# A change to a kernel

A Trainium2 kernel in raw Bass. Each change is traced through the code before it is run; then its result is given, and at the end why.

## The inputs

From the reference program:

~~~python
kernel_name = 'mk_gnn_ffn_d1_gnn_r8_7fe556'
~~~

The reference program's inputs, by name, type and shape:

~~~text
x: float32 [6250, 512]
src: int32 [106250]
dst: int32 [106250]
L0_gnn_W_self: float32 [512, 512]
L0_gnn_b_self: float32 [512]
L0_gnn_W_neigh: float32 [512, 512]
L0_gnn_gamma: float32 [512]
L0_gnn_beta: float32 [512]
L0_gnn_alpha: float32 []
L0_ffn_w_gate: float32 [1408, 512]
L0_ffn_w_up: float32 [1408, 512]
L0_ffn_w_down: float32 [512, 1408]
~~~

## The kernel

This version passes the check below. Parts that the changes do not touch are left out, as marked.

~~~python
from contextlib import ExitStack
import numpy as np
import concourse.bass as bass
from concourse import mybir
ALU = mybir.AluOpType
ACT = mybir.ActivationFunctionType
F32 = mybir.dt.float32
F16 = mybir.dt.float16
I32 = mybir.dt.int32
AX = mybir.AxisListType
RMAX = bass.bass_isa.ReduceOp.max
P = 128
EPS = 1e-5
XSCALE = 1024.0
RSQRT_GUESS = float(0x5F1FFFF9 - (1 << 31))
RSQRT_FIRST, RSQRT_GAIN = 2.38924456, 0.703952253
EXPONENT_BITS = 0x7F800000
TWICE_BIAS_BITS = float(0x7F000000)
STEPS = 18
SHARED = STEPS // 2
TICKS = 18
BIG = float(1 << 17)
FAR = 20000.0
def after(eng, s, n):
    if n > 0:
        eng.wait_ge(s, n)
def build(nc, x, src, dst, W_self, b_self, W_neigh, gamma, beta, alpha, w_gate, w_up, w_down, out):
    N, D = x.shape
    E = src.shape[0]
    FFN = w_gate.shape[0]
    KT = D // P
    FT = FFN // P
    NG = FT * KT
    BLOCKS = -(-N // P)
    LAST = N - (BLOCKS - 1) * P
    PASS = STEPS * P
    EP = 125
    SEG = 17
    EROW = E // EP
    NSEG = EROW // SEG
    assert EP * NSEG * SEG == E
    GROUP = 7
    GROUPS = BLOCKS // GROUP
    assert GROUP * GROUPS == BLOCKS
    SIZE = [1] + [4] * 12
    FIRST = [sum(SIZE[:c]) for c in range(len(SIZE))]
    CHUNKS = len(SIZE)
    assert sum(SIZE) == BLOCKS
    WIDTH = [min(N - f * P, n * P) for f, n in zip(FIRST, SIZE)]
    CHUNK_OF = [c for c in range(CHUNKS) for _ in range(SIZE[c])]
    HELD_X, HELD_Y = 8, KT
    HELD = HELD_X + HELD_Y + FT
    HELD_BLOCKS = [7, 10, 12, 15, 18, 20, 23, 26, 28, 31, 34, 36] + list(range(BLOCKS - FT, BLOCKS))
    assert len(HELD_BLOCKS) == HELD
    NTH_HELD = {b: d for d, b in enumerate(HELD_BLOCKS)}
    LATER = [b for b in range(BLOCKS) if b not in NTH_HELD]
    NTH_LATER = {b: n for n, b in enumerate(LATER)}
    LATER_AT = [3, 6, 9, 12]
    HELD_IN = [6, 5, 4, 4, 4]
    HELD_FIRST = 5
    assert sum(HELD_IN) == HELD and HELD_BLOCKS[0] >= len(HELD_IN) + 2
    HELD_AT = {}
    d = 0
    for t, count in enumerate(HELD_IN):
        quarters = [(d + q // KT, q % KT) for q in range(count * KT)]
        ahead = HELD_FIRST * KT if t == 0 else 0
        HELD_AT[t, -1] = quarters[:ahead]
        rest = quarters[ahead:]
        if t == 1:
            HELD_AT[t, 0], rest = rest[:KT], rest[KT:]
        for n, quarter in enumerate(rest):
            HELD_AT.setdefault((t, 2 + n * 16 // len(rest)), []).append(quarter)
        d += count
    LANES = 6
    FROM_LANES = 5
    GROUPS_OF = {"up": KT, "down": FT, "own": KT, "out": 1}
    XJR, X1R = 2, 12
    sums_left = [(c, kind, i, w) for c in range(CHUNKS)
                 for kind, n in (("up", FT), ("down", 2)) for i in range(n) for w in range(2)]
    own_left = [b for b in LATER if b >= FROM_LANES]
    FSTEPS, BEFORE, in_bank, turn = [], {}, [None] * LANES, 0
    AT = {}
    PACE, EVEN = 38.0, 35.0
    READY_TICKS = {BLOCKS // 5: 20.8, CHUNKS - 1: 16.2}
    pos, own_free, outs_left = 5.12, [0] * (FROM_LANES + XJR - 1) + [5.6], []
    while sums_left or outs_left or any(in_bank):
        turn += 1
        for bank_of in range(LANES):
            if turn < bank_of:
                continue
            held_sums, g = in_bank[bank_of] or (None, 0)
            if held_sums is None or g == GROUPS_OF[held_sums[1]]:
                in_bank[bank_of] = None
                if held_sums == (CHUNKS - 1, "down", 1, 1):
                    outs_left += range(FIRST[-1], BLOCKS)
                own_at = max(own_left[0] - 0.75, own_free[NTH_LATER[own_left[0]]]) if own_left else 2 * BLOCKS
                if outs_left:
                    b = outs_left.pop(0)
                    job = (CHUNK_OF[b], "out", b, 0)
                elif own_at <= pos:
                    b = own_left.pop(0)
                    own_free.append(BLOCKS)
                    job = (CHUNK_OF[b], "own", b, 0)
                elif sums_left:
                    job = sums_left.pop(0)
                else:
# ... lines 107 to 110 left out
            c, kind, i, w = held_sums
            if c and (kind, i, g, w) == ("up", 0, 0, 0):
                pos = max(pos, FIRST[c] + SIZE[c] + 1 + READY_TICKS.get(c, 19.2) / TICKS, 7.1)
            t, k = int(pos), int((pos - int(pos)) * TICKS)
            AT.setdefault((t, k), []).append(len(FSTEPS))
# ... lines 116 to 121 left out
    SID = {key[:5]: s for s, key in enumerate(FSTEPS)}
    NSTEPS = len(FSTEPS)
    TAKES = {}
# ... lines 125 to 127 left out
    for t in range(2, BLOCKS + 2):
        c = CHUNK_OF[t - 2]
        ups_of = [[at for at, steps in AT.items() for s in steps if FSTEPS[s][0] == n and FSTEPS[s][1] == "up"] for n in (c - 2, c)]
        assert c < 2 or max(ups_of[0]) < (t, 12), (t, max(ups_of[0]))
        assert min(ups_of[1]) >= ((t + 1, 1) if t < BLOCKS + 1 else (t, 16)), (t, min(ups_of[1]))
    SLOT_OF = {s: t for (t, k), steps in AT.items() for s in steps}
    def norm_tick(t):
        return 7 if t < BLOCKS + 1 else 4
    AGG_AT = [[] for _ in range(TICKS)]
    for j in range(STEPS):
        AGG_AT[2 + j * (TICKS - 2) // STEPS].append(j)
    def is_last(kind, g):
        return kind == "own" or g == GROUPS_OF[kind] - 1
    BY_VECTOR, NTH = {}, {}
# ... lines 142 to 148 left out
    HIGH_AT = {SID[c, "up", f, KT - 1, 1] + 3: (c, f) for c in range(CHUNKS) for f in range(FT)}
    ends = [SID[c, "up", f, KT - 1, 1] for c in range(CHUNKS) for f in range(FT)]
    LOW_AT = {a + min(6, b - a - 1): divmod(u, FT) for u, (a, b) in enumerate(zip(ends, ends[2:] + [NSTEPS + 6] * 2))}
    DN_NTH = {key: n + 1 for n, key in enumerate(sorted(
# ... lines 153 to 156 left out
    LAST_DOWN = [max(SID[c, "down", i, FT - 1, w] for i in range(2) for w in range(2)) for c in range(CHUNKS)]
    assert len(HIGH_AT) == len(LOW_AT) == CHUNKS * FT and max(LOW_AT) < NSTEPS
    assert all(b - a > 3 for a, b in zip(ends, ends[2:]))
    AT_OF = {s: at for at, steps in AT.items() for s in steps}
    for (c, g), s in TAKES.items():
        assert s > max(low for low, of in LOW_AT.items() if of == (c, g))
    for s, (c, f) in HIGH_AT.items():
        assert not c or s >= max(SID[c - 1, "down", i, f, w] for i in range(2) for w in range(2))
    assert all(AT_OF[s] < (i, 15) and AT_OF[s] > (i - 1, 1)
               for s, (c, kind, i, g, w, bank_of) in enumerate(FSTEPS) if kind == "own")
    TURN_AT, ADD_TICK = {}, {}
# ... lines 168 to 176 left out
    OUT_SID = {i: s for s, (c, kind, i, g, w, bank_of) in enumerate(FSTEPS) if kind == "out"}
    assert list(OUT_SID) == list(range(FIRST[-1], BLOCKS))
    ADD_AT = {}
# ... lines 180 to 182 left out
    SLOTS = max(AT)[0] + 1
    def last_use_of_x1T(c):
        return max(SID[c, "up", i, KT - 1, w] for i in range(FT) for w in range(2)) + 1
    def last_use_of_hT(c, f):
        return max(SID[c, "down", i, f, w] for i in range(2) for w in range(2)) + 1
    RANGES_FROM = 9
    LOAD_AHEAD = 19
    TILE_AT, TURN_TILE_AT = {}, {}
# ... lines 191 to 194 left out
        for _ in range(count):
# ... lines 196 to 198 left out
    TILE_BLOCK = {n: at for at, tiles in TILE_AT.items() for n in tiles}
    PIECES = [(0, 0, 16), (0, 16, 28), (0, 28, NG)] + [(1, lo, min(lo + 8, NG)) for lo in range(0, NG, 8)] + [
        (2, FT * i, FT * i + FT) for i in range(KT)]
    PIECE_AT = {}
# ... lines 203 to 207 left out
    table = nc.dram_tensor("node_table", (BLOCKS * P, 2 * D), F16, kind="Internal").ap()
    own_rows = nc.dram_tensor("own_rows", ((BLOCKS + 1) * P, D), F32, kind="Internal").ap()
    BIAS = BLOCKS * P
    xnt_rows = nc.dram_tensor("xnt_rows", (BLOCKS * P, D), F32, kind="Internal").ap()
    src_pad = nc.dram_tensor("src_pad", (E + PASS,), I32, kind="Internal").ap()
    dst_pad = nc.dram_tensor("dst_pad", (E + PASS,), F32, kind="Internal").ap()
    with ExitStack() as ctx:
        def sb(name, shape, dt):
            return ctx.enter_context(nc.sbuf_tensor(name, shape, dt))
        def bank(name):
            return ctx.enter_context(nc.psum_tensor(name, [P, 512], F32))
        def sem(name):
            return ctx.enter_context(nc.semaphore(name))
        rows = sb("rows", [P, STEPS, 2 * D], F16)
        tern = sb("tern", [P, 3, NG, P], F16)
        x1T = sb("x1T", [P, 2, 2, KT, 512], F16)
# ... lines 224 to 228 left out
        HSR = 3
# ... lines 230 to 241 left out
        zeros = sb("zeros", [P, P], F16)
# ... lines 243 to 281 left out
        XLAST = rows32[:, 2 * GROUP]
# ... lines 283 to 286 left out
        hflat = hT[:, :, :, :].rearrange("p a b c -> p (a b c)")
        x1Tflat = x1T[:, :, :, :, :].rearrange("p a b c d -> p (a b c d)")
        wstage = hflat.bitcast(F32).rearrange("p (g k) -> p g k", g=NG)
        wneigh = acc[:, :, :, :].rearrange("p a b d -> p (a b) d")
# ... lines 291 to 293 left out
        WTR = 3
        wtern = hsxflat[:, 4 * D:7 * D].rearrange("p (n g k) -> p n g k", n=WTR, g=KT)
        work16 = work[:, :, :].rearrange("p a b -> p (a b)").bitcast(F16).rearrange("p (a b) -> p a b", b=2 * D)
        YR = 6
        ystage = [work16[:, i] for i in range(3)] + [hsxflat[:, i * D:(i + 2) * D] for i in (8, 10)] + [x1[:, X1R - 1].bitcast(F16)]
        XTR = 6
        xnT_ring = [tile.rearrange("p (k n) -> p k n", k=KT) for i in range(3) for tile in (work[:, 3 + i], rows32[:, 15 + i])]
        held = [x1Tflat.bitcast(F32)[:, i * D:(i + 1) * D].rearrange("p (k n) -> p k n", k=KT) for i in range(HELD_X)]
        held += [yT[:, i, :].rearrange("p (k n) -> p k n", k=KT) for i in range(HELD_Y)]
        held += [hflat.bitcast(F32)[:, i * D:(i + 1) * D].rearrange("p (k n) -> p k n", k=KT) for i in range(FT)]
        def xb(i):
            return XLAST if i == BLOCKS - 1 else xgroup[(i // GROUP) % 3][:, i % GROUP]
        def xnT(i):
            return held[NTH_HELD[i]] if i in NTH_HELD else xnT_ring[NTH_LATER[i] % XTR]
# ... lines 308 to 312 left out
        YB = LANES
        own_ps = f_ps[LANES - 1]
        t_ps, y_ps = [agg_ps, side_ps], f_ps
        h, t2, neg, x1s = work[:, 0], work[:, 1], work[:, 2], work[:, 3]
        outb = [work[:, i] for i in (4, 5, 1, 2)]
        def nth_out(b):
            return (b % 2, b // 2) if b < BLOCKS - 2 else (2 + b % 2, 0)
        HSDR = 4
        hsd = [acc[:, i // 2, i % 2] for i in range(HSDR)]
        LOADED = [(0, 1), (1, 2), (2, 4), (4, 7)] + [(GROUP * g, GROUP * g + GROUP) for g in range(1, GROUPS)]
        STAT = LOADED
        ld_x = [sem(f"ld_x{g}") for g in range(6)]
        ROWS_R = 14
        ld_row = [sem(f"ld_row{i}") for i in range(ROWS_R)]
        ld_xlast, ld_dst, ld_pads, ld_const, ld_neigh, ld_self = (
            sem(n) for n in ("ld_xlast", "ld_dst", "ld_pads", "ld_const", "ld_neigh", "ld_self"))
        ld_w = [sem(f"ld_w{q}") for q in range(len(PIECES))]
        st_y = [sem(f"st_y{i}") for i in range(YR)]
        st_xt = [sem(f"st_xt{i}") for i in range(XTR)]
        st_bias = sem("st_bias")
        pool_c, pool_w, pool_rng, pool_max, pool_tern = (
            sem(n) for n in ("pool_c", "pool_w", "pool_rng", "pool_max", "pool_tern"))
        v_pro, v_stat, v_wmax, v_osc, v_ylo = (
            sem(n) for n in ("v_pro", "v_stat", "v_wmax", "v_osc", "v_ylo"))
        v_dst, v_rng, v_rngi, v_cmp, v_fmax, v_scl = (
            sem(n) for n in ("v_dst", "v_rng", "v_rngi", "v_cmp", "v_fmax", "v_scl"))
        a_xn, a_xnT, a_yhi, a_abs = (sem(n) for n in ("a_xn", "a_xnT", "a_yhi", "a_abs"))
        p_t0, p_y = (sem(n) for n in ("p_t0", "p_y"))
        ld_tern = [sem(f"ld_tern{i}") for i in range(WTR)]
        ld_x1T = sem("ld_x1T")
        ld_idx = [sem(f"ld_idx{i}") for i in range(2)]
        ld_dv = [sem(f"ld_dv{i}") for i in range(2)]
        ld_own = [sem(f"ld_own{i}") for i in range(HSR)]
        ld_xj = [sem(f"ld_xj{i}") for i in range(XJR)]
        ld_hsd = [sem(f"ld_hsd{i}") for i in range(HSDR)]
        st_hsd = [sem(f"st_hsd{i}") for i in range(HSDR)]
        st_out = [sem(f"st_out{i}") for i in range(4)]
        gathered = [sem(f"gathered{i}") for i in range(SHARED)]
        v_dl, v_hot, v_degs, v_inv, v_h0, v_chain, v_t2, v_xx, v_x1, v_n1, v_lo1, v_hsd, v_own = (
            sem(n) for n in ("v_dl", "v_hot", "v_degs", "v_inv", "v_h0", "v_chain", "v_t2", "v_xx", "v_x1", "v_n1", "v_lo1", "v_hsd",
                             "v_own"))
        p_used, p_deg, p_sd, p_own, p_ff, p_t4 = (
            sem(n) for n in ("p_used", "p_deg", "p_sd", "p_own", "p_ff", "p_t4"))
        a_xx, a_neg, a_x1s, a_hi1, a_scaled, a_silu, a_hi, a_dn = (
            sem(n) for n in ("a_xx", "a_neg", "a_x1s", "a_hi1", "a_scaled", "a_silu", "a_hi", "a_dn"))
        v_scaled, v_h, v_hlo, v_out, v_dn = (sem(n) for n in ("v_scaled", "v_h", "v_hlo", "v_out", "v_dn"))
        o_ld, o_hot, o_rows, o_used, o_agg, o_hs, o_sum, o_st, o_dl, o_inv = (
            sem(n) for n in ("o_ld", "o_hot", "o_rows", "o_used", "o_agg", "o_hs", "o_sum", "o_st", "o_dl", "o_inv"))
        sp_turn, pool_turn = sem("sp_turn"), sem("pool_turn")
        def out_bank(b):
            return f_ps[FSTEPS[OUT_SID[b]][5]] if b in OUT_SID else side_ps
        EARLY = len(HELD_IN)
        def sums(b):
            return f_ps[0] if b < EARLY and b % 2 else agg_ps
        def held_bank(d):
            return f_ps[(2 + d) % 4] if d < HELD_FIRST else f_ps[2 + d % 2]
        def halves(b):
            return hsx[:, (b + 1) % HSR, 0:D].bitcast(F16).rearrange("p (a d) -> p a d", a=2)
        def turned_used(eng, b):
            if b < FROM_LANES:
                eng.wait_ge(p_own, NTH_LATER[b] + 1)
            else:
                eng.wait_ge(p_ff, SID[CHUNK_OF[b], "own", b, KT - 1, 0] + 1)
        def ups(c, f):
            return c * FT + f
        block_ctx = ctx.enter_context(nc.Block())
        @block_ctx.sync
        def _(sp):
            def load_x(g):
                lo, hi = LOADED[g]
                buf = xgroup[(lo // GROUP) % 3][:, lo % GROUP:lo % GROUP + hi - lo]
                sp.dma_start(buf, x[lo * P:hi * P, :].rearrange("(t p) d -> p t d", p=P)).then_inc(ld_x[g], 16)
            def load_block(b):
                sp.wait_ge(a_xn, b - 3 * GROUP + 1)
                if b >= 3 * GROUP + ROWS_R:
                    sp.wait_ge(v_stat, (b - ROWS_R) // GROUP + 4)
                sp.dma_start(xb(b), x[b * P:(b + 1) * P, :]).then_inc(ld_row[(b - 3 * GROUP) % ROWS_R], 16)
            by_tile = [w.rearrange("(i p) (g k) -> p i g k", p=P, k=P) for w in (w_gate, w_up, w_down)]
            def load_piece(q):
                w, lo, hi = PIECES[q]
                if w:
                    sp.wait_ge(v_cmp, (w - 1) * FT + (hi - 1) // KT + 1)
                groups = KT if w < 2 else FT
                sp.dma_start(wstage[:, lo:hi].rearrange("p (i g) k -> p i g k", g=groups),
                             by_tile[w][:, lo // groups:hi // groups]).then_inc(ld_w[q], 16)
# ... lines 398 to 404 left out
            def load_edges(b):
                if b >= 2:
                    for i in range(SHARED):
                        sp.wait_ge(gathered[i], 32 * (b - 1))
                    sp.wait_ge(v_dl, b - 1)
                at = sp.value_load(rangei[0:1, b:b + 1], min_val=0, max_val=E)
                sp.dma_start(idx[:, b % 2, :], src_pad[bass.ds(at, PASS)].rearrange("(p e) -> p e", p=P)).then_inc(
                    ld_idx[b % 2], 16)
                sp.dma_start(dstv[:, b % 2, :], dst_pad[bass.ds(at, PASS)].rearrange("(p e) -> p e", p=P)).then_inc(
                    ld_dv[b % 2], 16)
            def load_once(i):
# ... lines 416 to 419 left out
                if i == 3:
                    sp.dma_start(dst_i, dst.rearrange("(p e) -> p e", p=EP)).then_inc(ld_dst, 16)
                    sp.wait_ge(pool_c, 1)
                    sp.dma_start(XLAST[0:LAST], x[N - LAST:N, :]).then_inc(ld_xlast, 16)
                if i == 4:
# ... lines 425 to 428 left out
                if i == 30:
                    sp.dma_start(gamma_b[:, :], gamma.rearrange("(a d) -> a d", a=1).broadcast_to((P, D))).then_inc(ld_const, 16)
                    sp.dma_start(beta_b[:, :], beta.rearrange("(a d) -> a d", a=1).broadcast_to((P, D))).then_inc(ld_const, 16)
                    sp.dma_start(alpha_c[:, :], alpha.rearrange("(a d) -> a d", a=1).broadcast_to((P, 1))).then_inc(ld_const, 16)
                if i == 32:
                    sp.dma_start(own_rows[BIAS:BIAS + P, :], b_self.rearrange("(a d) -> a d", a=1).broadcast_to((P, D))).then_inc(
                        st_bias, 16)
                if 34 <= i < 34 + KT:
# ... lines 437 to 443 left out
            def store_table(i):
                sp.wait_ge(a_yhi, i + 1)
                sp.wait_ge(v_ylo, i + 1)
                sp.dma_start(table[i * P:(i + 1) * P, :], ystage[i % YR]).then_inc(st_y[i % YR], 16)
            def turn_weights(n):
                w, i = divmod(n, FT)
                sp.wait_ge(pool_tern, n + 1)
                if n == FT:
                    sp.wait_ge(v_rng, 1)
                sp.dma_start_transpose(tern[:, w, i * KT:(i + 1) * KT, :], wtern[:, n % WTR].rearrange("p g k -> p (g k)")).then_inc(
                    ld_tern[n % WTR], 16)
            def store_turned(i):
                n = NTH_LATER[i]
                sp.wait_ge(a_xnT, i + 1)
                sp.dma_start(xnt_rows[i * P:(i + 1) * P, :], xnT(i).rearrange("p k n -> p (k n)")).then_inc(st_xt[n % XTR], 16)
# ... lines 459 to 494 left out
                                sp.dma_start(idx_o[:, :], src_pad[bass.ds(at, PASS)].rearrange(
                                    "(p e) -> p e", p=P)).then_inc(o_ld, 16)
                                sp.dma_start(dstv_o[:, :], dst_pad[bass.ds(at, PASS)].rearrange(
                                    "(p e) -> p e", p=P)).then_inc(o_ld, 16)
                                sp.reg_add(passes, passes, 1)
                            m = sp.snap(blocks_)
                            row = sp.snap(b * P)
                            sp.dma_start(hsx[:, 0, 0:D], own_rows[BIAS:BIAS + P, :]).then_inc(o_hs, 16)
                            sp.wait_ge(o_sum, m + 2)
                            sp.sem_inc(sp_turn, 1)
                            sp.dma_start(own_rows[bass.ds(row, P), :], hsx[:, 0, 0:D]).then_inc(o_st, 16)
                            sp.wait_ge(o_st, m * 16 + 16)
                            sp.sem_inc(sp_turn, 1)
                            sp.reg_add(blocks_, blocks_, 1)
            overflow()
            def begun(b):
                at = sp.value_load(rangei[0:1, 3 * BLOCKS + 1 + b:3 * BLOCKS + 2 + b], min_val=0, max_val=BIAS)
                return own_rows[bass.ds(at, P), :]
            def turn_x1(b):
                c = CHUNK_OF[b]
                n = (b - FIRST[c]) * P
                if c >= 2:
                    sp.wait_ge(p_ff, last_use_of_x1T(c - 2))
                elif b == 0:
                    sp.wait_ge(p_sd, HELD_X)
                sp.wait_ge(a_hi1, b + 1)
                sp.wait_ge(v_lo1, b + 1)
                sp.dma_start_transpose(x1T[:, c % 2].rearrange("p a k n -> p (a k) n")[:, :, n:n + P],
                                       halves(b).rearrange("p a d -> p (a d)")).then_inc(ld_x1T, 16)
            def load_own(b):
                if b >= HSR:
                    sp.wait_ge(v_x1, b - HSR + 1)
                if b >= 4:
                    sp.wait_ge(ld_x1T, 16 * (b - 3))
                n = LAST if b == BLOCKS - 1 else P
                sp.dma_start(hsx[:, b % HSR, 0:D], own_rows[b * P:(b + 1) * P, :] if b in NTH_HELD else begun(b)).then_inc(
                    ld_own[b % HSR], 16)
                sp.dma_start(hsx[0:n, b % HSR, D:], x[b * P:b * P + n, :]).then_inc(ld_own[b % HSR], 16)
            def load_turned(b):
                n = NTH_LATER[b]
                if n >= XJR:
                    turned_used(sp, LATER[n - XJR])
                sp.dma_start(xj[:, n % XJR].rearrange("p k n -> p (k n)"), xnt_rows[b * P:(b + 1) * P, :]).then_inc(
                    ld_xj[n % XJR], 16)
            def load_held(d):
                after(sp, st_hsd[d % HSDR], 16 * (d // HSDR))
                sp.dma_start(hsd[d % HSDR], begun(HELD_BLOCKS[d])).then_inc(ld_hsd[d % HSDR], 16)
            def store_held(d):
                sp.wait_ge(v_hsd, d + 1)
                b = HELD_BLOCKS[d]
                sp.dma_start(own_rows[b * P:(b + 1) * P, :], hsd[d % HSDR]).then_inc(st_hsd[d % HSDR], 16)
            def next_held(d):
                store_held(d)
                if d >= 1 and d + HSDR - 1 < HELD:
                    load_held(d + HSDR - 1)
            def store_out(b):
                sp.wait_ge(v_out, b + 1)
                n = LAST if b == BLOCKS - 1 else P
                sp.dma_start(out[b * P:b * P + n, :], outb[nth_out(b)[0]][0:n]).then_inc(st_out[nth_out(b)[0]], 16)
# ... lines 554 to 560 left out
            for t in range(SLOTS):
                for d, quarter in HELD_AT.get((t, -1), ()):
                    if quarter == KT - 1:
                        next_held(d)
                if t == len(HELD_IN):
                    for i in range(HSDR):
                        sp.wait_ge(st_hsd[i], 16 * len(range(i, HELD, HSDR)))
                for k in range(TICKS):
                    for d, quarter in HELD_AT.get((t, k), ()):
                        if quarter == KT - 1:
                            next_held(d)
                    if k == 13 and t < FROM_LANES:
                        load_turned(LATER[NTH_LATER[t] + XJR])
                    for s in AT.get((t, k), ()):
                        c, kind, i, g, w, bank_of = FSTEPS[s]
                        if (kind, g) == ("own", KT - 1) and NTH_LATER[i] + XJR < len(LATER):
                            load_turned(LATER[NTH_LATER[i] + XJR])
                        for b in ADD_AT.get(s, ()):
                            store_out(b)
                    if k == norm_tick(t) + 4 and 0 <= t - 2 < BLOCKS:
                        turn_x1(t - 2)
                    if k == 12 and t + 2 < BLOCKS:
                        load_edges(t + 2)
                    if k == 16 and t + 2 < BLOCKS:
                        load_own(t + 2)
                    if (t, k) in ADD_TICK:
                        store_out(ADD_TICK[t, k])
            for b in range(BLOCKS - 4, BLOCKS):
                i, n = nth_out(b)
                sp.wait_ge(st_out[i], 16 * (n + 1))
        @block_ctx.gpsimd
        def _(pool):
            pool.memset(XLAST, 0.0)
            pool.memset(padi[:, :], 0)
            pool.memset(padf[:, :], -1.0).then_inc(pool_c, 1)
            pool.memset(identf[:, :], 0.0)
            pool.memset(ident[:, :], 0.0).then_inc(pool_c, 1)
            pool.wait_ge(pool_c, 2)
            pool.affine_select(out=identf[:, :], in_=identf[:, :], compare_op=ALU.not_equal, fill=1.0, base=0,
                               pattern=[[-1, P]], channel_multiplier=1)
            pool.affine_select(out=ident[:, :], in_=ident[:, :], compare_op=ALU.not_equal, fill=1.0, base=0,
                               pattern=[[-1, P]], channel_multiplier=1).then_inc(pool_c, 1)
            pool.memset(ones[:, :], 1.0)
            pool.memset(zeros[:, :], 0.0)
            pool.memset(ranges[:, :], 0.0)
            pool.iota(rangei[:, 0:BLOCKS], pattern=[[P, BLOCKS]], base=0, channel_multiplier=0)
            pool.iota(posi[:, :], pattern=[[SEG, NSEG]], base=0, channel_multiplier=EROW).then_inc(pool_c, 1)
            pool.iota(node_j[:, :, :], pattern=[[1, P], [0, STEPS]], base=0, channel_multiplier=0,
                      allow_small_or_imprecise_dtypes=True).then_inc(pool_c, 1)
            pool.wait_ge(v_wmax, 1)
            pool.partition_all_reduce(wmaxa[:, :], wmax[:, :], P, RMAX).then_inc(pool_w, 1)
            def tern_tile(n):
                pool.wait_ge(v_cmp, n + 1)
                if n >= WTR:
                    pool.wait_ge(ld_tern[n % WTR], 16 * (n // WTR))
                pool.tensor_tensor(wtern[:, n % WTR], wcmp[:, n % 2, 0], wcmp[:, n % 2, 1], ALU.subtract).then_inc(pool_tern, 1)
            for i in range(BLOCKS):
                for n in TILE_AT.get(i, ()):
                    tern_tile(n)
                if i == RANGES_FROM + 8:
                    pool.wait_ge(v_rng, 1)
                    pool.partition_all_reduce(rangem[:, :], ranges[:, :], P, RMAX).then_inc(pool_rng, 1)
                if i == 40:
                    pool.wait_ge(v_fmax, 1)
                    pool.partition_all_reduce(fmaxa[:, :], fmax[:, :], P, RMAX).then_inc(pool_max, 1)
            pool.wait_ge(v_rngi, 1)
            pool.wait_ge(a_xn, BLOCKS)
# ... lines 628 to 632 left out
            def gather(of, j, s):
                pool.indirect_dma_start(
                    out=rows[:, j, :], out_offset=None, in_=table[:, :],
                    in_offset=bass.IndirectOffsetOnAxis(ap=of[:, j:j + 1], axis=0)).then_inc(s, 16)
# ... lines 637 to 648 left out
                                pool.wait_ge(o_used, n + 1)
                                pool.sem_inc(pool_turn, 1)
                                for j in range(STEPS):
                                    gather(idx_o, j, o_rows)
                                pool.reg_add(passes, passes, 1)
                            n = pool.snap(passes)
                            pool.wait_ge(o_used, n + 1)
                            pool.sem_inc(pool_turn, 1)
            overflow()
            for b in range(BLOCKS):
                pool.wait_ge(ld_idx[b % 2], 16 * (b // 2 + 1))
                for j in range(STEPS):
                    after(pool, p_used, (b - 1) * STEPS + j + 1 if b else 0)
                    after(pool, gathered[j % SHARED], 16 * (2 * b + j // SHARED))
                    gather(idx[:, b % 2], j, gathered[j % SHARED])
        @block_ctx.tensor
        def _(pe):
            pe.sem_inc(o_used, 1)
            pe.wait_ge(pool_c, 4)
            def turn0(i):
                pe.wait_ge(a_xn, i + 1)
                after(pe, a_xnT, i - 1)
                for k in range(KT):
                    mm = pe.transpose(t_ps[i % 2][:, k * P:(k + 1) * P], xn[i % 3][:, k * P:(k + 1) * P], identf[:, :])
                mm.then_inc(p_t0, 1)
            def product(to, turned_rows, weight, k):
                return pe.matmul(to[:, :], turned_rows[:, k, :], weight[:, k, :], start=(k == 0), stop=(k == KT - 1),
                                 skip_group_check=True)
            turn0(0)
            for i in range(BLOCKS):
                if 0 < i < BLOCKS - 1:
                    turn0(i + 1)
                pe.wait_ge(a_xnT, i + 1)
                after(pe, a_yhi, i - YB + 1)
                after(pe, v_ylo, i - YB + 1)
                if i == 0:
                    pe.wait_ge(ld_neigh, 16)
                for k in range(KT):
                    mm = product(y_ps[i % YB], xnT(i), wneigh, k)
                mm.then_inc(p_y, 1)
                if i == 0:
                    turn0(1)
            def overflow():
# ... lines 692 to 695 left out
                with pe.If(any_ > 0):
# ... lines 697 to 699 left out
                    with pe.Fori(0, BLOCKS) as b:
                        beyond = pe.value_load(rangei[0:1, bass.ds(b + 2 * BLOCKS, 1)], min_val=0, max_val=E)
                        with pe.If(beyond > 0):
                            m = pe.snap(blocks_)
                            pe.wait_ge(o_sum, m + 1)
                            pe.matmul(agg_ps[:, :], zeros[:, :], tern[:, 0, 0:KT, :].rearrange("p g k -> p (g k)"), start=True, stop=False,
                                      skip_group_check=True)
                            pe.matmul(own_ps[:, 0:1], zeros[:, :], ones[:, 0:1], start=True, stop=False,
                                      skip_group_check=True)
                            with pe.Fori(0, beyond + PASS, PASS):
                                n = pe.snap(passes)
                                pe.wait_ge(o_hot, n + 1)
                                pe.wait_ge(o_rows, n * (16 * STEPS) + 16 * STEPS)
                                for j in range(STEPS):
                                    pe.matmul(own_ps[:, 0:1], hot[:, 1, :, j], ones[:, 0:1], start=False, stop=False,
                                              skip_group_check=True)
                                    for part in range(2):
                                        mm = pe.matmul(agg_ps[:, :], hot[:, 1, :, j], rows[:, j, part * D:(part + 1) * D],
                                                       start=False, stop=False, skip_group_check=True)
                                mm.then_inc(o_used, 1)
                                pe.reg_add(passes, passes, 1)
                            pe.matmul(agg_ps[:, 0:1], zeros[:, :], ones[:, 0:1], start=False, stop=True,
                                      skip_group_check=True)
                            pe.matmul(own_ps[:, 0:1], zeros[:, :], ones[:, 0:1], start=False, stop=True,
                                      skip_group_check=True).then_inc(o_agg, 1)
                            pe.wait_ge(o_sum, m + 2)
                            pe.reg_add(blocks_, blocks_, 1)
            def weights_turned():
                for i in range(WTR):
                    pe.wait_ge(ld_tern[i], 16 * len(range(i, 3 * FT, WTR)))
            pe.wait_ge(v_rngi, 1)
            overflow()
            def degree(b):
                pe.wait_ge(v_degs, 3 * (b + 1))
                after(pe, v_inv, b)
                after(pe, v_out, turned_back[0])
                pe.matmul(side_ps[:, 0:1], degs[:, :], ones[:, 0:1], start=True, stop=True).then_inc(p_deg, 1)
            def sum_step(b, j):
                agg = sums(b)
# ... lines 739 to 744 left out
                pe.matmul(agg[:, :], hot[:, b % 2, :, j], rows[:, j, 0:D], start=(j == 0), stop=False,
                          skip_group_check=True)
                mm = pe.matmul(agg[:, :], hot[:, b % 2, :, j], rows[:, j, D:2 * D], start=False, stop=(j == STEPS - 1),
                               skip_group_check=True)
                mm.then_inc(p_used, 1)
            def held_part(d, k):
                if k == 0:
                    if d < KT:
                        n = max(i for i in range(BLOCKS) if f_ps[i % YB] is held_bank(d))
                        pe.wait_ge(a_yhi, n + 1)
                        pe.wait_ge(v_ylo, n + 1)
                    after(pe, v_hsd, d - 1)
                mm = product(held_bank(d), held[d], wself, k)
                if k == KT - 1:
                    mm.then_inc(p_sd, 1)
            def own_part(b, k):
                n = NTH_LATER[b]
                if k == 0:
                    after(pe, v_own, n)
                    pe.wait_ge(ld_xj[n % XJR], 16 * (n // XJR + 1))
                mm = product(own_ps, xj[:, n % XJR], wself, k)
                if k == KT - 1:
                    mm.then_inc(p_own, 1)
            turned_back = [0]
            def turn_out(b, degrees):
# ... lines 770 to 779 left out
                for k in range(KT):
                    mm = pe.transpose(out_bank(b)[:, k * P:(k + 1) * P], yT[:, k, t * P:(t + 1) * P], identf[:, :])
                mm.then_inc(p_t4 if c < CHUNKS - 1 else p_ff, 1)
            def step(s):
                if s == 0:
# ... lines 785 to 789 left out
                if kind == "own" and g:
                    product(f_ps[bank_of], xj[:, NTH_LATER[i] % XJR], wself, g).then_inc(p_ff, 1)
                    return
                if g:
# ... lines 794 to 820 left out
                if kind == "own":
                    pe.wait_ge(ld_xj[NTH_LATER[i] % XJR], 16 * (NTH_LATER[i] // XJR + 1))
                    product(f_ps[bank_of], xj[:, NTH_LATER[i] % XJR], wself, g).then_inc(p_ff, 1)
                    return
                if up:
                    if g == 0 and w == 0 and i == 0:
                        last = FIRST[c] + SIZE[c]
                        pe.wait_ge(ld_x1T, 16 * last)
                    lhs = tern[:, w, i * KT + g, :]
                    parts = [x1T[:, c % 2, part, g, 0:width] for part in range(2)]
# ... lines 831 to 835 left out
                pe.matmul(to, lhs, parts[0], start=g == 0, stop=False, skip_group_check=True)
                pe.matmul(to, lhs, parts[1], start=False, stop=True, skip_group_check=True).then_inc(p_ff, 1)
            pe.wait_ge(v_scl, 1)
            pe.wait_ge(ld_self, 16 * KT)
# ... lines 840 to 859 left out
        def _(act):
            def stat_group(i):
                return next(g for g, (lo, hi) in enumerate(STAT) if i < hi)
            def normalised(i):
                act.wait_ge(v_stat, stat_group(i) + 1)
                after(act, p_t0, i - 2)
                act.activation(xn[i % 3], xb(i), ACT.Identity, bias=nmr[:, i:i + 1], scale=rstd[:, i:i + 1]).then_inc(a_xn, 1)
            def turned(i):
                act.wait_ge(p_t0, i + 1)
                if i in NTH_LATER:
                    n = NTH_LATER[i]
                    if n >= XTR:
                        act.wait_ge(p_y, LATER[n - XTR] + 1)
                        act.wait_ge(st_xt[n % XTR], 16 * (n // XTR))
                elif NTH_HELD[i] >= HELD_X + HELD_Y:
                    act.wait_ge(v_cmp, 2 * FT + NTH_HELD[i] - HELD_X - HELD_Y + 1)
                act.activation(xnT(i).rearrange("p k n -> p (k n)"), t_ps[i % 2][:, :], ACT.Copy).then_inc(a_xnT, 1)
            def y_high(i):
                act.wait_ge(p_y, i + 1)
                after(act, st_y[i % YR], 16 * (i // YR))
                if i == 0:
                    act.wait_ge(v_osc, 1)
                act.activation(ystage[i % YR][:, 0:D], y_ps[i % YB][:, :], ACT.Copy, scale=osc[:, 0:1]).then_inc(a_yhi, 1)
            def add_absolutes(n):
                w, i = divmod(n, FT)
                lo, hi = i * KT, (i + 1) * KT
                for q, (of, first, last) in enumerate(PIECES):
                    if of == w and first < hi and lo < last:
                        act.wait_ge(ld_w[q], 16)
                after(act, a_abs, n)
                for g in range(lo, hi):
                    ins = act.activation(absolutes[:, g - lo], wstage[:, g, :], ACT.Abs, accum_out=scl[:, w, g:g + 1])
                ins.then_inc(a_abs, 1)
# ... lines 893 to 907 left out
            def step(s):
# ... lines 909 to 913 left out
                if not is_last(kind, g):
                    if not BY_VECTOR[s]:
                        act.wait_ge(p_ff, s + 1)
                        act.activation(ps, ps, ACT.Copy, scale=ratio[:, w if up else 2, j:j + 1]).then_inc(a_scaled, 1)
                elif up and w == 0:
                    u = ups(c, i)
                    act.wait_ge(p_ff, s + 1)
                    after(act, v_h, u - 1)
                    if u == 0:
                        for n in range(HSDR):
                            act.wait_ge(st_hsd[n], 16 * len(range(n, HELD, HSDR)))
                    act.activation(acc[:, 0, u % 2, 0:width], ps, ACT.Silu, scale=scl[:, 0, j:j + 1]).then_inc(a_silu, 1)
                elif kind == "down" and not (c == CHUNKS - 1 and w):
                    act.wait_ge(p_ff, s + 1)
                    after(act, p_t4, FIRST[c])
                    act.activation(yT[:, 2 * i + w, 0:width], ps, ACT.Copy, scale=scl[:, 2, j:j + 1]).then_inc(a_dn, 1)
                if s in HIGH_AT:
                    hc, f = HIGH_AT[s]
                    u, width = ups(hc, f), WIDTH[hc]
                    act.wait_ge(v_h, u + 1)
                    if hc:
                        act.wait_ge(p_ff, last_use_of_hT(hc - 1, f))
                    else:
                        act.wait_ge(p_sd, HELD)
                    act.activation(hT[:, 0, f, 0:width], acc[:, 1, u % 2, 0:width], ACT.Copy).then_inc(a_hi, 1)
            def residual(b):
                act.wait_ge(ld_own[b % HSR], 32 * (b // HSR + 1))
                act.activation(hsx[:, b % HSR, D:], hsx[:, b % HSR, D:], ACT.Identity, bias=nmr[:, b:b + 1],
                               scale=rstd1[:, b:b + 1]).then_inc(a_xx, 1)
            def slope(b):
                act.wait_ge(v_t2, b + 1)
                after(act, v_xx, b)
                act.activation(neg, t2, ACT.Relu, scale=-1.0).then_inc(a_neg, 1)
            def norm_x1(b):
                act.wait_ge(v_n1, b + 1)
                after(act, v_lo1, b)
                act.activation(x1s, x1[:, b % X1R], ACT.Identity, bias=nmn[:, 0:1], scale=rsn[:, 1:2]).then_inc(a_x1s, 1)
            def high_x1(b):
                act.wait_ge(a_x1s, b + 1)
                act.wait_ge(v_h0, min(b + 2, BLOCKS))
                act.activation(halves(b)[:, 0], x1s, ACT.Copy, scale=XSCALE).then_inc(a_hi1, 1)
            for t in range(SLOTS):
                for k in range(TICKS):
                    for s in AT.get((t, k), ()):
                        step(s)
                    if k == 4 and t < BLOCKS:
                        residual(t)
                    if k == norm_tick(t) and 0 <= t - 2 < BLOCKS:
                        norm_x1(t - 2)
                    if k == 9 and 0 <= t - 1 < BLOCKS:
                        slope(t - 1)
                    if k == norm_tick(t) + 1 and 0 <= t - 2 < BLOCKS:
                        high_x1(t - 2)
        @block_ctx.vector
        def _(dve):
            dve.sem_inc(o_sum, 1)
            linked = [0]
            def link(ins):
                ins.then_inc(v_pro, 1)
                linked[0] += 1
                dve.wait_ge(v_pro, linked[0])
            def block_stats(b):
                src_ = xb(b)
                link(dve.bn_stats(st6p[:, :], src_))
                link(dve.bn_aggr(mv[:, b, :], st6p[:, :]))
            def group_scales(lo, hi):
                n = hi - lo
                a, vh, yc, y = tmp[:, 0, 0:n], tmp[:, 1, 0:n], tmp[:, 2, 0:n], rstd[:, lo:hi]
                link(dve.tensor_scalar(a, mv[:, lo:hi, 1], EPS, None, ALU.add))
                dve.tensor_scalar(vh, a, 64.0 / 9.0, None, ALU.mult)
                link(dve.tensor_scalar(y.bitcast(I32), a.bitcast(I32), -0.5, RSQRT_GUESS, ALU.mult, ALU.add))
                dve.tensor_scalar(yc, y, RSQRT_GAIN * 3.0 / 8.0, None, ALU.mult)
# ... lines 986 to 994 left out
            def largest_weight():
                dve.wait_ge(ld_neigh, 16)
                dve.tensor_reduce(wmax[:, 0:1], wneigh.rearrange("p k d -> p (k d)"), AX.X, ALU.max,
                                  apply_absolute_value=True).then_inc(v_wmax, 1)
            def table_scale():
                dve.wait_ge(pool_w, 1)
                link(dve.tensor_scalar(fsc[:, 0, :], wmaxa[:, :], 1e-30, None, ALU.max))
                link(dve.reciprocal(fsc[:, 1, :], fsc[:, 0, :]))
                link(dve.tensor_scalar(fsc[:, 2, :].bitcast(I32), fsc[:, 1, :].bitcast(I32), EXPONENT_BITS, None, ALU.bitwise_and))
                link(dve.tensor_scalar(osc[:, :], fsc[:, 2, :], 2.0 ** 6, None, ALU.mult))
                dve.sem_inc(v_osc, 1)
            def y_low(i):
                dve.wait_ge(a_yhi, i + 1)
                dve.scalar_tensor_tensor(out=ystage[i % YR][:, D:2 * D], in0=y_ps[i % YB][:, :], scalar=osc[:, 0:1],
                                         in1=ystage[i % YR][:, 0:D], op0=ALU.mult, op1=ALU.subtract).then_inc(v_ylo, 1)
            def over_blocks(v):
                return v[0:EP, None, :].broadcast_to((EP, BLOCKS, NSEG))
            def over_segs(v):
                return v[0:EP, :, None].broadcast_to((EP, BLOCKS, NSEG))
            def edge_ranges(i):
                if i == RANGES_FROM:
# ... lines 1016 to 1020 left out
                    dve.tensor_reduce(segs[0:EP, 1, :], seg3, AX.X, ALU.max)
                    dve.wait_ge(pool_c, 4)
                    dve.tensor_copy(base[:, :], rangei[:, 0:BLOCKS])
                    link(dve.tensor_scalar(top[:, :], rangei[:, 0:BLOCKS], float(P - 1), None, ALU.add))
# ... lines 1025 to 1040 left out
                if i == RANGES_FROM + 15:
                    dve.wait_ge(pool_rng, 1)
                    link(dve.tensor_scalar(rangem[:, 0:BLOCKS], rangem[:, 0:BLOCKS], -1.0, BIG, ALU.mult, ALU.add))
                    link(dve.tensor_scalar(rangem[:, 0:BLOCKS], rangem[:, 0:BLOCKS], float(E), None, ALU.min))
# ... lines 1045 to 1057 left out
            def compare_tile(n):
                w, i = divmod(n, FT)
                lo, hi = i * KT, (i + 1) * KT
                tile, scale = wstage[:, lo:hi, :], scl[:, w, lo:hi]
                dve.wait_ge(a_abs, n + 1)
                link(dve.tensor_scalar(scale, scale, 1.0 / P, EPS, ALU.mult, ALU.add))
                after(dve, pool_tern, n - 1)
                over = scale[:, :, None].broadcast_to((P, KT, P))
                dve.scalar_tensor_tensor(out=wcmp[:, n % 2, 0], in0=over, scalar=0.5, in1=tile, op0=ALU.mult, op1=ALU.is_lt)
                dve.scalar_tensor_tensor(out=wcmp[:, n % 2, 1], in0=over, scalar=-0.5, in1=tile, op0=ALU.mult,
                                         op1=ALU.is_gt).then_inc(v_cmp, 1)
            def largest_scales():
                dve.tensor_reduce(fmax[:, 0:1], scl[:, 0, :], AX.X, ALU.max)
                dve.tensor_reduce(fmax[:, 1:2], scl[:, 1, :], AX.X, ALU.max).then_inc(v_fmax, 1)
            def hidden_scale():
                dve.wait_ge(pool_max, 1)
                dve.tensor_scalar(rstd1[:, :], rstd[:, :], 1.0, None, ALU.add)
                link(dve.tensor_scalar(hsc[:, 0:1], fmaxa[:, 0:1], fmaxa[:, 1:2], float(D * D) / 2.0 ** 15, ALU.mult, ALU.mult))
# ... lines 1076 to 1084 left out
            def one_hot(b):
                dve.wait_ge(ld_dv[b % 2], 16 * (b // 2 + 1))
                after(dve, v_hot, b)
                dve.tensor_scalar(dstl[:, :], dstv[:, b % 2, :], base_m[:, b:b + 1], None, ALU.subtract).then_inc(v_dl, 1)
                dve.wait_ge(v_dl, b + 1)
                after(dve, p_used, (b - 1) * STEPS)
                dve.tensor_tensor(hot[:, b % 2, :, :], dstl[:, None, :].broadcast_to((P, P, STEPS)), node_j[:, :, :],
                                  ALU.is_equal).then_inc(v_hot, 1)
            def count_edges(b):
                dve.wait_ge(v_hot, b + 1)
                after(dve, p_deg, b)
                for lo, hi in ((0, 44), (44, 88), (88, P)):
                    with nc.allow_low_precision(reason="whole numbers up to STEPS"):
                        dve.tensor_reduce(degs[:, lo:hi], hot[:, b % 2, lo:hi, :], AX.X, ALU.add).then_inc(v_degs, 1)
                    yield
# ... lines 1100 to 1114 left out
            for i in range(BLOCKS):
# ... lines 1116 to 1132 left out
                if i == BLOCKS - 2:
                    dve.wait_ge(ld_pads, 64)
                    dve.wait_ge(pool_c, 5)
                    one_hot(0)
                if i == BLOCKS - 1:
# ... lines 1138 to 1176 left out
            def chain(ins):
                ins.then_inc(v_chain, 1)
                chained[0] += 1
            def chain_done():
                after(dve, v_chain, chained[0])
            def degree_ratio(b):
                dve.wait_ge(p_deg, b + 1)
                after(dve, v_h0, b - 1)
                chain_done()
                chain(dve.tensor_scalar(inv[:, 2:3], side_ps[:, 0:1], 1.0, osc[:, 0:1], ALU.max, ALU.mult))
                chain_done()
                dve.reciprocal(inv[:, b % 2:b % 2 + 1], inv[:, 2:3]).then_inc(v_inv, 1)
            def held_own(d):
                dve.wait_ge(p_sd, d + 1)
                dve.wait_ge(ld_hsd[d % HSDR], 16 * (d // HSDR + 1))
                dve.tensor_tensor(hsd[d % HSDR], held_bank(d)[:, :], hsd[d % HSDR], ALU.add).then_inc(v_hsd, 1)
            def add_own(b):
                turned_used(dve, b)
                dve.wait_ge(ld_own[b % HSR], 32 * (b // HSR + 1))
                own_ = hsx[:, b % HSR, 0:D]
                in_bank_ = own_ps if b < FROM_LANES else f_ps[FSTEPS[SID[CHUNK_OF[b], "own", b, 0, 0]][5]]
                dve.tensor_tensor(own_, in_bank_[:, :], own_, ALU.add).then_inc(v_own, 1)
            def add_out(b):
                i, n = nth_out(b)
                if b in OUT_SID:
                    dve.wait_ge(p_ff, OUT_SID[b] + 1)
                else:
                    dve.wait_ge(p_t4, b + 1)
                after(dve, st_out[i], 16 * n)
                dve.tensor_tensor(outb[i], out_bank(b)[:, :], x1[:, b % X1R], ALU.add).then_inc(v_out, 1)
            def step(s):
# ... lines 1208 to 1212 left out
                if not is_last(kind, g):
                    if BY_VECTOR[s]:
                        dve.wait_ge(p_ff, s + 1)
                        dve.tensor_scalar(ps, ps, ratio[:, w if up else 2, j:j + 1], None, ALU.mult).then_inc(v_scaled, 1)
                elif up and w == 1:
                    u = ups(c, i)
                    dve.wait_ge(p_ff, s + 1)
                    dve.wait_ge(a_silu, u + 1)
                    after(dve, a_hi, u - 1)
# ... lines 1222 to 1224 left out
                elif kind == "down" and c == CHUNKS - 1 and w:
                    dve.wait_ge(p_ff, s + 1)
                    dve.wait_ge(p_t4, FIRST[c])
                    dve.tensor_scalar(yT[:, 2 * i + w, 0:width], ps, scl[:, 2, j:j + 1], None, ALU.mult).then_inc(v_dn, 1)
                if (kind, g) == ("own", KT - 1):
# ... lines 1230 to 1236 left out
            def low_x1(b):
                dve.wait_ge(a_hi1, b + 1)
                dve.scalar_tensor_tensor(out=halves(b)[:, 1], in0=x1s, scalar=XSCALE, in1=halves(b)[:, 0], op0=ALU.mult,
                                         op1=ALU.subtract).then_inc(v_lo1, 1)
            def norms(t):
                b, b2 = t - 1, t - 2
# ... lines 1243 to 1353 left out
_INS = ["x", "src", "dst", "L0_gnn_W_self", "L0_gnn_b_self", "L0_gnn_W_neigh", "L0_gnn_gamma", "L0_gnn_beta",
        "L0_gnn_alpha", "L0_ffn_w_gate", "L0_ffn_w_up", "L0_ffn_w_down"]
def kernel(**inputs):
# ... lines 1357 to 1360 left out
    for name in _INS:
# ... lines 1362 to 1365 left out
        args.append(nc.dram_tensor(f"in_{name}", a.shape, mybir.dt.from_np(a.dtype), kind="ExternalInput").ap())
    shape = np.shape(inputs["x"])
    args.append(nc.dram_tensor("out_nodes", shape, F32, kind="ExternalOutput").ap())
# ... lines 1369 to 1372 left out
~~~

## The check

Each version is built for the chip and then run in the instruction-level simulator with its race detector on. The run must end, and the outputs must be finite and agree with the reference within bounds. A version can fail by a data race, a semaphore race, a deadlock, NaN or inf, wrong values, a read of memory that it has not written, or a refusal by the build. The simulator fills memory that was never written with NaN and refuses most reads of bytes that still belong to an earlier tile.

## Change 1, to the kernel above

~~~diff
--- before.py
+++ after.py
@@ -73,6 +73,7 @@
         d += count
     LANES = 6
     FROM_LANES = 5
+    WARM = 13
     GROUPS_OF = {"up": KT, "down": FT, "own": KT, "out": 1}
     XJR, X1R = 2, 12
     sums_left = [(c, kind, i, w) for c in range(CHUNKS)
@@ -330,8 +331,8 @@
         st_y = [sem(f"st_y{i}") for i in range(YR)]
         st_xt = [sem(f"st_xt{i}") for i in range(XTR)]
         st_bias = sem("st_bias")
-        pool_c, pool_w, pool_rng, pool_max, pool_tern = (
-            sem(n) for n in ("pool_c", "pool_w", "pool_rng", "pool_max", "pool_tern"))
+        pool_z, pool_c, pool_w, pool_rng, pool_max, pool_tern = (
+            sem(n) for n in ("pool_z", "pool_c", "pool_w", "pool_rng", "pool_max", "pool_tern"))
         v_pro, v_stat, v_wmax, v_osc, v_ylo = (
             sem(n) for n in ("v_pro", "v_stat", "v_wmax", "v_osc", "v_ylo"))
         v_dst, v_rng, v_rngi, v_cmp, v_fmax, v_scl = (
@@ -510,17 +511,6 @@
             def begun(b):
                 at = sp.value_load(rangei[0:1, 3 * BLOCKS + 1 + b:3 * BLOCKS + 2 + b], min_val=0, max_val=BIAS)
                 return own_rows[bass.ds(at, P), :]
-            def turn_x1(b):
-                c = CHUNK_OF[b]
-                n = (b - FIRST[c]) * P
-                if c >= 2:
-                    sp.wait_ge(p_ff, last_use_of_x1T(c - 2))
-                elif b == 0:
-                    sp.wait_ge(p_sd, HELD_X)
-                sp.wait_ge(a_hi1, b + 1)
-                sp.wait_ge(v_lo1, b + 1)
-                sp.dma_start_transpose(x1T[:, c % 2].rearrange("p a k n -> p (a k) n")[:, :, n:n + P],
-                                       halves(b).rearrange("p a d -> p (a d)")).then_inc(ld_x1T, 16)
             def load_own(b):
                 if b >= HSR:
                     sp.wait_ge(v_x1, b - HSR + 1)
@@ -577,8 +567,6 @@
                             load_turned(LATER[NTH_LATER[i] + XJR])
                         for b in ADD_AT.get(s, ()):
                             store_out(b)
-                    if k == norm_tick(t) + 4 and 0 <= t - 2 < BLOCKS:
-                        turn_x1(t - 2)
                     if k == 12 and t + 2 < BLOCKS:
                         load_edges(t + 2)
                     if k == 16 and t + 2 < BLOCKS:
@@ -590,6 +578,7 @@
                 sp.wait_ge(st_out[i], 16 * (n + 1))
         @block_ctx.gpsimd
         def _(pool):
+            pool.memset(zeros[:, :], 0.0).then_inc(pool_z, 1)
             pool.memset(XLAST, 0.0)
             pool.memset(padi[:, :], 0)
             pool.memset(padf[:, :], -1.0).then_inc(pool_c, 1)
@@ -601,7 +590,6 @@
             pool.affine_select(out=ident[:, :], in_=ident[:, :], compare_op=ALU.not_equal, fill=1.0, base=0,
                                pattern=[[-1, P]], channel_multiplier=1).then_inc(pool_c, 1)
             pool.memset(ones[:, :], 1.0)
-            pool.memset(zeros[:, :], 0.0)
             pool.memset(ranges[:, :], 0.0)
             pool.iota(rangei[:, 0:BLOCKS], pattern=[[P, BLOCKS]], base=0, channel_multiplier=0)
             pool.iota(posi[:, :], pattern=[[SEG, NSEG]], base=0, channel_multiplier=EROW).then_inc(pool_c, 1)
@@ -664,6 +652,9 @@
         @block_ctx.tensor
         def _(pe):
             pe.sem_inc(o_used, 1)
+            pe.wait_ge(pool_z, 1)
+            for _ in range(WARM):
+                pe.matmul(y_ps[0][:, :], zeros[:, :], zeros[:, None, :].broadcast_to((P, KT, P)), start=True, stop=True)
             pe.wait_ge(pool_c, 4)
             def turn0(i):
                 pe.wait_ge(a_xn, i + 1)
@@ -948,6 +939,19 @@
                 act.wait_ge(v_n1, b + 1)
                 after(act, v_lo1, b)
                 act.activation(x1s, x1[:, b % X1R], ACT.Identity, bias=nmn[:, 0:1], scale=rsn[:, 1:2]).then_inc(a_x1s, 1)
+            def turn_x1(b):
+                c = CHUNK_OF[b]
+                n = (b - FIRST[c]) * P
+                if c >= 2:
+                    act.wait_ge(p_ff, last_use_of_x1T(c - 2))
+                elif b == 0:
+                    act.wait_ge(p_sd, HELD_X)
+                act.wait_ge(a_hi1, b + 1)
+                act.wait_ge(v_lo1, b + 1)
+                if b:
+                    act.wait_ge(ld_x1T, 16 * b)
+                act.dma_start_transpose(x1T[:, c % 2].rearrange("p a k n -> p (a k) n")[:, :, n:n + P],
+                                       halves(b).rearrange("p a d -> p (a d)")).then_inc(ld_x1T, 16)
             def high_x1(b):
                 act.wait_ge(a_x1s, b + 1)
                 act.wait_ge(v_h0, min(b + 2, BLOCKS))
@@ -964,6 +968,8 @@
                         slope(t - 1)
                     if k == norm_tick(t) + 1 and 0 <= t - 2 < BLOCKS:
                         high_x1(t - 2)
+                    if k == norm_tick(t) + 5 and 0 <= t - 2 < BLOCKS:
+                        turn_x1(t - 2)
         @block_ctx.vector
         def _(dve):
             dve.sem_inc(o_sum, 1)
~~~

### Trace

1. The diff, hunk by hunk.
 - `WARM = 13`: a Python constant.
 - Semaphore `pool_z` is added.
 - `turn_x1` leaves the SP program. With it go SP's waits on `p_ff`, `p_sd`, `a_hi1` and `v_lo1`, and its call at tick `norm_tick(t) + 4`.
 - Pool: the memset of `zeros` moves to the front and increments `pool_z`.
 - PE: waits `pool_z >= 1`, then issues 13 matmuls of `zeros` into `y_ps[0]`, which is `f_ps[0]`.
 - ACT: gains `turn_x1` with an extra wait `ld_x1T >= 16*b`, called at tick `norm_tick(t) + 5`.

2. Constants. `HELD_IN` sums to 23 and `HELD = 8 + KT + FT`. The bank width of 512 equals D, so KT = 4 and FT = 11. `SIZE` sums to BLOCKS = 49. `x1T` has 2\*2\*4\*512 fp16 = 16 KiB per partition, exactly the 8 held tiles of 2 KiB.

3. Semaphores. `PIECES` has 3 + 6 + 4 = 13 entries. Adding the printed names gives about 152 before and 153 after. That is below the 256 on the core, of which some are reserved.

4. `zeros`. Is it written before each reader? Its only printed writer is now Pool's first instruction, and the increment sits on that memset. PE's first read follows `pe.wait_ge(pool_z, 1)`, and later PE reads (overflow) come after it in PE's stream. `pool_c` still counts padf 1, ident 2, affine 3, posi 4, node_j 5. No waiter on `pool_c` shifts.

5. Warm matmul operands. The stationary operand is `zeros` [128,128] fp16. The moving one is `zeros[:, None, :].broadcast_to((P, KT, P))`, 4\*128 = 512 elements from SBUF. The output is 512 fp32, one 2 KiB bank. Partition dim 0 steps one row and the zero step lies in a later free dim, which an operand's access pattern can carry. The output is written as a 2-D view while the moving operand is 3-D with the same count. Whether the builder compares ranks is not shown; the element counts agree. `start=True, stop=True` makes each a closed group, as in `degree`.

6. Bank `f_ps[0]`. Who touches it next? At i = 0, `product(y_ps[0], ...)` with `start=(k == 0)` clears the bits and overwrites. It is PE after PE, and the Trainium skill states that matmuls complete in program order. The first reader is ACT `y_high(0)` after `p_y >= 1`, attached to that later product. Only PE and the readers behind `p_y` appear there in the prologue, so the warm matmuls meet no other engine on the bank. Zeros times zeros leaves finite data.

7. Does the move lose an ordering for SP? The waits removed from SP were `p_ff`, `p_sd`, `a_hi1`, `v_lo1`. Remaining SP writes in the main loop include:
 - `load_edges(b)` waits `gathered[i]` and `v_dl` itself.
 - `load_turned` calls `turned_used` from the second ring turn on.
 - `load_held` waits `st_hsd`, and `store_out` waits `v_out`.
 - `load_own(b)` overwrites `hsx[:, b % 3]` and waits `v_x1 >= b-2` and `ld_x1T >= 16*(b-3)`.
 Lines 554 to 560 are left out.

8. The `hsx` ring with numbers. `halves(b)` lies in slot (b+1)%3. `load_own(4)` writes slot 1, last used by `halves(0)`, and waits `ld_x1T >= 16`, so transpose 0 has landed. `load_own(20)` writes slot 2, where `halves(16)` was (17%3 = 2), and waits 272 = 16\*17, so transposes 0..16 are in. `load_own(48)` writes slot 0 over `halves(44)` and waits 720 = 16\*45. For b = 3 the slot has no earlier halves. Own rows under `halves(b)` are guarded by `v_h0 >= min(b+2, BLOCKS)` in `high_x1`.

9. Can these counts be met by the wrong increments? SP no longer issues the transposes, so ACT could run ahead. Transpose b is issued only after `ld_x1T >= 16*b`, and only transposes increment it. At most one is in flight, so 16\*(b-3) always means 0..b-4 complete. PE's `16 * last` is likewise exact: 16 for chunk 0, 80 for chunk 1, 784 at the end.

10. Transpose source and destination. `a_hi1 >= b+1` covers the high half even though ACT itself produced it, and `v_lo1 >= b+1` covers the low half from DVE. Destination: b = 0 waits `p_sd >= 8`, so all held tiles in `x1T` have been read; later transposes follow in ACT's stream. For c >= 2, `p_ff >= last_use_of_x1T(c-2)` protects the parity buffer. ACT is an HWDGE issuer, the dtype is fp16 and the destination is SBUF with 128 partitions: legal.

11. Two transposing streams. The weight transposes stay on SP, and the skill warns that two streams in flight corrupt each other. ACT's first transpose comes in slot 2 after `p_sd >= 8`. PE's held products lie after overflow and `ld_self`. `weights_turned` waits all of `ld_tern`, but its call is in left-out lines. Destinations `tern` and `x1T` are disjoint. The order on the chip is not fully shown; this stays a residual risk.

12. Deadlock: can ACT block on something that needs later ACT work? At (t,12) it waits for ups of chunk c-2. The assert gives `max(ups_of[0]) < (t, 12)`, so the latest is tick 11, and ACT issued its `step`s for those ticks earlier. Ups of chunk c itself start at (t+1,1) or later by the second assert, and at (50,16) at the earliest for t = 50. The last norm tick there is 4, the turn 9, so PE's `ld_x1T` wait comes after.

13. The `v_lo1` wait. ACT now blocks on DVE at tick 12 of the same slot. `low_x1(b)` needs only `a_hi1`, issued at tick 8, but its DVE tick is in left-out lines. Previously SP stood at tick 11 for the same value and ACT met it one slot later at `norm_x1(b+1)`. `slope` runs at tick 9, `residual` at 4, both before the new wait. A cycle would need DVE to place `low_x1` behind something ACT issues past tick 12; nothing printed does.

14. First trip against SP. In slot 2, SP reaches `load_own(4)` at tick 16 and waits for transpose 0. That needs `p_sd >= 8`; slots 0 and 1 hold 6 + 5 = 11 held blocks, whose `next_held` SP has issued. SP now blocks later than it did at tick 11.

15. Weighing. No fault is established. The riskiest new access is ACT's transpose reading `halves(b)` against SP's reload of that slot, closed by `sp.wait_ge(ld_x1T, 16 * (b - 3))` together with `act.wait_ge(ld_x1T, 16 * b)`. Residual doubts are the rank of the warm moving operand, the unseen tick of `low_x1` and the unseen place of `weights_turned`. The forecast is a pass.

Verdict before the run: it passes the check (chance of passing: 82 in 100).

### Result

The version passed the check.

## Why change 1 passed

A near version failed with a semaphore race:

~~~text
SemaphoreRace: Activation (I-17726) increments semaphore 178:ld_x1T from 16 to 32 and is not ordered after SP (I-998)'s wait for it >= 16, which can be met by Activation (I-17712) (incremented it to 16) and also by this update: on hardware the wait may pass after either.
~~~

From that version to this one:

~~~diff
--- before.py
+++ after.py
@@ -949,4 +949,6 @@
                 act.wait_ge(a_hi1, b + 1)
                 act.wait_ge(v_lo1, b + 1)
+                if b:
+                    act.wait_ge(ld_x1T, 16 * b)
                 act.dma_start_transpose(x1T[:, c % 2].rearrange("p a k n -> p (a k) n")[:, :, n:n + P],
                                        halves(b).rearrange("p a d -> p (a d)")).then_inc(ld_x1T, 16)
~~~

The change moves `turn_x1` from SP to ACT. While SP issued the transposes, its own `sp.wait_ge(ld_x1T, 16 * (b - 3))` in `load_own(b)` stood between one transpose and the next, up to transpose 45. In slot 2, SP issued transpose 0, then `load_own(4)` waited for 16, and only later did SP issue transpose 1. On ACT, that SP wait no longer holds back the next issuer.

The near version lacks `act.wait_ge(ld_x1T, 16 * b)`. Its message names SP's wait for `ld_x1T` >= 16 and an ACT increment from 16 to 32 that is not ordered after it. The value 16 fits `load_own(4)`, and the two updates are likely those of transposes 0 and 1.

The deciding rule is in the message: a wait must not be one that can also be met by an update ordered neither after the wait nor after the updates that the wait counts. The Trainium skill's DMA page gives the chip's reason. A DMA raises its semaphore through up to 16 engines that finish separately, so two in flight can fill one count between them. SP could then reload `hsx` slot 1 while transpose 0 still reads it (not run).

With the added lines, transpose 1 is issued only after the count reaches 16, transpose 2 after 32, and transpose 48 after 768. At most one is in flight, so a count of 16 can come only from transpose 0.

The trace in hindsight. The forecast was right. Step 9 decided it: "At most one is in flight". Step 8 supplied the slots and counts (16, 272, 720), which recount correctly.



The result settles for the build and simulator the operand rank left open in step 5, and the deadlock doubt of step 13, which rested on the unprinted tick of `low_x1`. Step 11 rested on the unprinted call of `weights_turned`. The printed lines leave open whether SP's weight transposes have all landed before ACT's first one. Step 11's remark on disjoint destinations does not help there, since the Trainium skill says that two transposing streams in flight can corrupt both outputs; step 11 itself kept that as a residual risk.

To carry over. When DMAs that share one semaphore move to another issuing engine, check whether a wait on the old issuer was what kept them one at a time, and whether the new issuer waits for the previous DMA's full count before each issue.
